# Moving the layer-norm prologue arithmetic and the staging copies of the last pipeline steps from GpSimd to the Vector engine

A Trainium2 kernel in raw Bass, reviewed for correctness before it was run.

## The reference

~~~python
import numpy as np
import jax
import jax.numpy as jnp
def _softmax(x, axis=-1):
    return jax.nn.softmax(x, axis=axis)
def _gelu(x):
    return jax.nn.gelu(x, approximate=True)
def _silu(x):
    return jax.nn.silu(x)
def _sigmoid(x):
    return jax.nn.sigmoid(x)
def _layernorm(x, axis=-1, eps=1e-05):
    m = jnp.mean(x, axis=axis, keepdims=True)
    v = jnp.var(x, axis=axis, keepdims=True)
    return (x - m) / jnp.sqrt(v + eps)
def _scatter_add(tgt, idx, src, axis=0):
    return tgt.at[idx].add(src)
def _segment_sum(src, seg, n):
    return jax.ops.segment_sum(src, seg, n)
kernel_name = 'mk_adj_ffn_d1_adj_r2_1a37ab'
def setup_inputs(seed: int=0):
    np.random.seed(seed)
    _w = jnp.asarray
    def _rec_inputs():
        import jax
        import jax.numpy as jnp
        _gk = jax.random.key(seed)
        x = -0.0002422 + 1 * jax.random.normal(jax.random.fold_in(_gk, 1), (128, 128, 128), jnp.float32)
        _a = jax.random.bernoulli(jax.random.fold_in(_gk, 2), 0.125, (128, 128, 128))
        _a = jnp.logical_or(_a, jnp.swapaxes(_a, -1, -2))
        _a = jnp.logical_or(_a, jnp.eye(128, dtype=bool))
        adj = _a.astype(jnp.int32)
        return (x, adj)
    x, adj = _rec_inputs()
    def _L0_gnn_setup():
        import jax, jax.numpy as jnp
        import numpy as np
        NEG_INF = -9000000000000000.0
        LEAKY_SLOPE = 0.2
        key = jax.random.key(seed)
        k1, k2, k3, k4, k5, k6 = jax.random.split(key, 6)
        B, N, D = (256, 200, 128)
        hidden = jax.random.normal(k1, (B, N, D), dtype=jnp.float32)
        adj = jax.random.randint(k2, (B, N, N), 0, 5, dtype=jnp.int32)
        a0 = jax.random.normal(k3, (D,), dtype=jnp.float32)
        a1 = jax.random.normal(k4, (D,), dtype=jnp.float32)
        a2 = jax.random.normal(k5, (D,), dtype=jnp.float32)
        a3 = jax.random.normal(k6, (D,), dtype=jnp.float32)
        return {'hidden': hidden, 'adj': adj, 'a0': a0, 'a1': a1, 'a2': a2, 'a3': a3}
    _L0_gnn_all = _L0_gnn_setup()
    _L0_gnn_in = {k: v for k, v in _L0_gnn_all.items() if k in ('a0', 'a1', 'a2', 'a3')}
    del _L0_gnn_all
    def _L0_ffn_setup():
        import jax, jax.numpy as jnp
        import numpy as np
        D_MODEL = 128
        N_EXPERTS = 16
        HIDDEN = 256
        SCALE = 0.02
        key = jax.random.key(seed)
        ks = jax.random.split(key, 5)
        x = jax.random.normal(ks[0], (4, 4096, D_MODEL), dtype=jnp.float32)
        gate_w = jax.random.normal(ks[1], (D_MODEL, N_EXPERTS), dtype=jnp.float32) * SCALE
        gate_b = jnp.zeros((N_EXPERTS,), dtype=jnp.float32)
        w1 = jax.random.normal(ks[2], (N_EXPERTS, D_MODEL, HIDDEN), dtype=jnp.float32) * SCALE
        w2 = jax.random.normal(ks[3], (N_EXPERTS, D_MODEL, HIDDEN), dtype=jnp.float32) * SCALE
        w3 = jax.random.normal(ks[4], (N_EXPERTS, HIDDEN, D_MODEL), dtype=jnp.float32) * SCALE
        return {'x': x, 'gate_w': gate_w, 'gate_b': gate_b, 'w1': w1, 'w2': w2, 'w3': w3}
    _L0_ffn_all = _L0_ffn_setup()
    _L0_ffn_in = {k: v for k, v in _L0_ffn_all.items() if k in ('gate_w', 'gate_b', 'w1', 'w2', 'w3')}
    del _L0_ffn_all
    return {'x': x, 'adj': adj, 'L0_gnn_a0': _L0_gnn_in['a0'], 'L0_gnn_a1': _L0_gnn_in['a1'], 'L0_gnn_a2': _L0_gnn_in['a2'], 'L0_gnn_a3': _L0_gnn_in['a3'], 'L0_ffn_gate_w': _L0_ffn_in['gate_w'], 'L0_ffn_gate_b': _L0_ffn_in['gate_b'], 'L0_ffn_w1': _L0_ffn_in['w1'], 'L0_ffn_w2': _L0_ffn_in['w2'], 'L0_ffn_w3': _L0_ffn_in['w3']}
def reference(x, adj, L0_gnn_a0, L0_gnn_a1, L0_gnn_a2, L0_gnn_a3, L0_ffn_gate_w, L0_ffn_gate_b, L0_ffn_w1, L0_ffn_w2, L0_ffn_w3):
    import jax
    import jax.numpy as jnp
    def _L0_gnn_ref(hidden, adj, a0, a1, a2, a3):
        import jax, jax.numpy as jnp
        import numpy as np
        NEG_INF = -9000000000000000.0
        LEAKY_SLOPE = 0.2
        def edge_score(a):
            s = jnp.einsum('bid,bjd->bij', hidden * a, hidden)
            return jax.nn.leaky_relu(s, LEAKY_SLOPE)
        e0, e1, e2, e3 = (edge_score(a0), edge_score(a1), edge_score(a2), edge_score(a3))
        alpha = jnp.where(adj == 1, e0, NEG_INF)
        alpha = jnp.where(adj == 2, e1, alpha)
        alpha = jnp.where(adj == 3, e2, alpha)
        alpha = jnp.where(adj == 4, e3, alpha)
        alpha = jax.nn.softmax(alpha, axis=-1)
        return jnp.matmul(alpha, hidden)
    def _L0_ffn_ref(x, gate_w, gate_b, w1, w2, w3):
        import jax, jax.numpy as jnp
        import numpy as np
        D_MODEL = 128
        N_EXPERTS = 16
        HIDDEN = 256
        SCALE = 0.02
        n_experts = w1.shape[0]
        logits = jnp.einsum('bsd,de->bse', x, gate_w) + gate_b
        probs = jax.nn.softmax(logits, axis=-1)
        top_probs, top_idx = jax.lax.top_k(probs, 2)
        top_probs = top_probs / jnp.sum(top_probs, axis=-1, keepdims=True)
        dispatch = jnp.sum(jax.nn.one_hot(top_idx, n_experts, dtype=x.dtype) * top_probs[..., None], axis=-2)
        h1 = jnp.einsum('bsd,edh->bseh', x, w1)
        h2 = jnp.einsum('bsd,edh->bseh', x, w2)
        hidden = jax.nn.silu(h1) * h2
        expert_out = jnp.einsum('bseh,eho->bseo', hidden, w3)
        return jnp.einsum('bseo,bse->bso', expert_out, dispatch)
    x = x + _L0_gnn_ref(_layernorm(x, axis=-1), adj, L0_gnn_a0, L0_gnn_a1, L0_gnn_a2, L0_gnn_a3)
    x = x + _L0_ffn_ref(_layernorm(x, axis=-1), L0_ffn_gate_w, L0_ffn_gate_b, L0_ffn_w1, L0_ffn_w2, L0_ffn_w3)
    return x
_drawn_inputs = setup_inputs
def setup_inputs(seed=0):
    import zlib
    import numpy as np
    out = dict(_drawn_inputs(seed))
    spreads = {'L0_ffn_gate_b': (0.0, 0.8)}
    factors = {'L0_ffn_gate_w': 8.0, 'L0_ffn_w1': 8.0, 'L0_ffn_w2': 8.0, 'L0_ffn_w3': 8.0}
    for name, (base, spread) in spreads.items():
        noise = np.random.default_rng([zlib.crc32(name.encode()), seed]).standard_normal(out[name].shape)
        drawn = base * np.exp(spread * noise) if base else spread * noise
        out[name] = jnp.asarray(drawn.astype(out[name].dtype))
    for name, factor in factors.items():
        out[name] = (out[name] * factor).astype(out[name].dtype)
    return out
~~~

## The kernel before

This version passed the check below.

Parts that the change does not touch are left out, as marked.

~~~python
import concourse.bass as bass
from concourse import mybir
from contextlib import ExitStack
def gnn_then_moe(nc: bass.Bass, x, adj, a0, a1, a2, a3, gate_w, gate_b, w1, w2, w3, out):
    f32, bf16, i32, u32, u16 = (mybir.dt.float32, mybir.dt.bfloat16, mybir.dt.int32, mybir.dt.uint32,
                                mybir.dt.uint16)
    ALU, ACT, AX = mybir.AluOpType, mybir.ActivationFunctionType, mybir.AxisListType.X
    ds = bass.ds
    P = 128
    B, N, D = x.shape
    E, _, H = w1.shape
    K = 4
    T = 4
    G = B // T
    C = T * D
    TOP = 2
    EPS = 1e-5
    SLOPE = 0.2
    ROOT = 2.0 ** 28
    SQUARES = 2
    TOKENS = B * N
    HC = H // P
    ROW = D + 6
    ROW2 = ROW + D
    RSTD, SHIFT, G0, SLOT1, G1, DEST = range(D, ROW)
    GATE = [G0, G1]
    W2 = 2 * P
    EW = 2 * H + HC * D
    UNIT = 1024
    AREA = 18 * UNIT
    IDLE = AREA - 3 * W2
    ROWS = E // 2 * AREA
    UP = 2 * H
    S = 12
    SURE = (TOKENS - E * (W2 - 1)) // W2
    PAIRS = TOKENS // W2 - SURE
    TILES = SURE + E // 2 + PAIRS
    TURNS_EACH = TILES // S
    BITS = 18
    MARK = 1 << BITS
    NOWHERE = 1 << 26
    EARLY = G - 6
    EARLY_TURNS = (EARLY * T * P - E * (W2 - 1)) // W2 // S
    LAST = 5
# ... lines 45 to 51 left out
    TILE = wholes[:first] + spread(mixed[:-LAST], spread(lones, wholes[first:])) + mixed[-LAST:]
    COPIES = [sum({"whole": 1, "lone": 0, "mixed": 2}[TILE[i][0]] for i in range(j % S, j + 1, S))
              for j in range(TILES)]
    HB, SB, XQ = 4, 6, 6
    T2 = 2 * T
    first_list = nc.dram_tensor("first_list", (ROWS, ROW), f32, kind="Internal").ap()
    second_list = nc.dram_tensor("second_list", (ROWS, ROW2), f32, kind="Internal").ap()
    x_v = x.rearrange("b n d -> n b d")
    adj_v = adj.rearrange("b n m -> n b m")
    table_row = nc.dram_tensor("table_row", (P, TOP), i32, kind="Internal").ap()
    out_rows = out.rearrange("b n d -> (b n) d")
    ctx = ExitStack()
    with ctx:
        def sb(name, shape, dt=f32):
            return ctx.enter_context(nc.sbuf_tensor(name, shape, dt))
        def pb(name, shape, dt=f32):
            return ctx.enter_context(nc.psum_tensor(name, shape, dt))
        def sem(name):
            return ctx.enter_context(nc.semaphore(name))
        X = sb("X", [P, XQ, C])
# ... lines 72 to 124 left out
        count = sb("count", [P, TOP, E])
        count_i = sb("count_i", [P, TOP, E], i32)
        full_i = sb("full_i", [P, TOP, E], i32)
        half_i = sb("half_i", [P, TOP, E], i32)
        units_i = sb("units_i", [P, TOP, E], i32)
        seq = sb("seq", [P, TOP, 3 * E])
        skip = sb("skip", [P, TOP, 3 * E])
# ... lines 132 to 136 left out
        tileno = sb("tileno", [P, 1])
        parity_i = sb("parity_i", [P, 1], i32)
        swap = sb("swap", [P, 1])
        past = sb("past", [P, TOP, 3 * E])
# ... lines 141 to 149 left out
        word = sb("word", [P, TOP])
        table = sb("table", [P, TOP], i32)
        table_i = sb("table_i", [1, P, TOP], i32)
        steps_f = sb("steps_f", [P, TOP, E])
        lone_i = sb("lone_i", [P, TOP, E], i32)
        early = sb("early", [P, TOP, E])
        ecount_i = sb("ecount_i", [P, E], i32)
        efull_i = sb("efull_i", [P, E], i32)
        eupto = sb("eupto", [P, E])
        epast = sb("epast", [P, E])
# ... lines 160 to 166 left out
        etable = sb("etable", [P, 1])
        etable_i = sb("etable_i", [1, P], i32)
        fstart = sb("fstart", [P, TOP, E])
        left = sb("left", [1, S])
        left_f = sb("left_f", [1, S])
        real_i = sb("real_i", [1, S], i32)
        padrow = sb("padrow", [P, TOP, E], i32)
        padf = sb("padf", [P, TOP, E])
        pads = sb("pads", [P, TOP, E])
        padding = sb("padding", [P, 2, ROW2])
        TURNS = 4
# ... lines 178 to 198 left out
        s_st1 = sem("s_st1")
        s_ve = sem("s_ve")
        s_rs = sem("s_rs")
        s_sh = sem("s_sh")
        s_neg = sem("s_neg")
        s_h = sem("s_h")
        s_hTp = sem("s_hTp")
# ... lines 206 to 219 left out
        s_x1 = sem("s_x1")
        s_st2 = sem("s_st2")
        s_x1Tp = sem("s_x1Tp")
        s_x1T = sem("s_x1T")
# ... lines 224 to 229 left out
        s_bestix = sem("s_bestix")
        s_dest = sem("s_dest")
        s_oh = sem("s_oh")
        s_cum = sem("s_cum")
# ... lines 234 to 241 left out
        s_slot = sem("s_slot")
        s_scat = [sem(f"s_scat{i}") for i in range(SB)]
        s_pad = sem("s_pad")
        s_count = sem("s_count")
# ... lines 246 to 271 left out
        CONSTS = 12
        AT = 2 * T * E
        def stage_v(p):
            return stage[:, p, :].rearrange("p (t c) -> p t c", t=T)
        def stage_pair(j):
            return stage[:, ds(2 * j % SB, 2), :].rearrange("p a (t c) -> p (a t) c", t=T)
        def wait(eng, s, value):
            if not isinstance(value, int) or value > 0:
# ... lines 280 to 285 left out
        LAST_LAG = 6
# ... lines 287 to 293 left out
        def pair(s, lag):
            return (s - lag) // 2 if 0 < s - lag < G and (s - lag) % 2 else None
        def norms(s):
            return slice(0 if s + 1 < G else 1, 2 if 0 <= s - 4 < G else 1)
        def tiles(eng, body, ahead, r, turns=1, between=None):
            first, end = r * TILES, (r + 1) * TILES
            def fixed(j):
# ... lines 301 to 317 left out
        def _(sp):
            def load_x(g):
                wait(sp, s_x1, g - XQ + 1)
                sp.dma_start(X[:, g % XQ, :].rearrange("p (t d) -> p t d", t=T),
                             x_v[:, ds(g * T, T), :]).then_inc(s_x[g % XQ], 16)
            def load_adj(g):
                wait(sp, s_squares, g - 1)
                sp.dma_start(adjt[:, g % 2, :].rearrange("p (t d) -> p t d", t=T),
                             adj_v[:, ds(g * T, T), :]).then_inc(s_adj[g % 2], 16)
            def load_expert(e):
                sp.dma_start(wts[:, ds(e * EW, H)], w1[ds(e, 1), :, :].rearrange("e d h -> d (e h)")
                             ).then_inc(s_w, 16)
                sp.dma_start(wts[:, ds(e * EW + H, H)], w2[ds(e, 1), :, :].rearrange("e d h -> d (e h)")
                             ).then_inc(s_w, 16)
                sp.dma_start(wts[:, ds(e * EW + 2 * H, HC * D)].rearrange("p (c o) -> p c o", c=HC),
                             w3[ds(e, 1), :, :].rearrange("e (c p) o -> p (e c) o", p=P)).then_inc(s_w, 16)
            load_x(0)
            load_adj(0)
# ... lines 336 to 352 left out
            def early_word(r, j):
                return sp.value_load(etable_i[0:1, ds(2 * j, 1)])
            def unit_word(r, i):
                return sp.value_load(table_i[0:1, ds(i, 1), r])
            def whole_word(r, j):
                return unit_word(r, 2 * j)
# ... lines 359 to 363 left out
            def copy_weights(word, u, a):
                e = (word >> BITS) & (E - 1)
                sp.dma_start(we[:, u, a, :], wts[:, ds(e * EW, UP)]).then_inc(s_we[u], 16)
            LISTS = ((first_list, ROW), (second_list, ROW2))
            def load_rows(r, word, u, a):
                rows, width = LISTS[r]
                sp.dma_start(xin[:, u, a, 0:width], rows[ds(rows_of(word), P), :]).then_inc(s_in[u], 16)
            def load_whole(r, word, u):
                rows, width = LISTS[r]
                sp.dma_start(xin[:, u, :, 0:width],
                             rows[ds(rows_of(word), W2), :].rearrange("(k p) c -> p k c", p=P)
                             ).then_inc(s_in[u], 16)
                sp.sem_inc(s_in[u], 16)
# ... lines 377 to 390 left out
            def load_whole_turns(r, word_of):
                with sp.Fori(r * TURNS_EACH + 1, r * TURNS_EACH + EARLY_TURNS) as n:
                    for u in range(S):
                        sp.wait_ge(s_z[u], n * 32)
                        sp.sem_inc(s_turn, 1)
                        load_whole(r, word_of(r, (n - r * TURNS_EACH) * S + u), u)
            for i in range(SB):
                sp.wait_ge(s_scat[i], len(range(i, EARLY, SB)) * T * 16)
            sp.wait_ge(s_w, 3 * E * 16)
            sp.wait_ge(s_etable, 1)
            for u in range(S):
                load_whole(0, early_word(0, u), u)
            load_whole_turns(0, early_word)
            for i in range(SB):
                sp.wait_ge(s_scat[i], len(range(i, G, SB)) * T * 16)
            sp.wait_ge(s_table, 16)
            sp.wait_ge(s_lone, 1)
# ... lines 408 to 426 left out
            for u in range(S):
                sp.wait_ge(s_z[u], 2 * TURNS_EACH * 32)
        @block.gpsimd
        def _(pool):
            nc.gpsimd.memset(ident[:, :], 0.0).then_inc(s_const2, 1)
            nc.gpsimd.memset(ones[:, :], 1.0).then_inc(s_const2, 1)
            nc.gpsimd.memset(minus_half[:, :, :], -0.5).then_inc(s_const, 1)
            nc.gpsimd.memset(before[:, :], 0.0).then_inc(s_const, 1)
            for k in range(SQUARES):
                nc.gpsimd.memset(shift[:, k:k + 1], -ROOT * (k + 1)).then_inc(s_const, 1)
            nc.gpsimd.memset(zeroE[:, :], 0.0).then_inc(s_const, 1)
            nc.gpsimd.memset(padding[:, :, :], 0.0).then_inc(s_const2, 1)
            nc.gpsimd.iota(eiota[:, :], [[1, E]], base=0, channel_multiplier=0,
                           allow_small_or_imprecise_dtypes=True).then_inc(s_const, 1)
            nc.gpsimd.iota(tileno[:, :], [[0, 1]], base=0, channel_multiplier=1,
                           allow_small_or_imprecise_dtypes=True).then_inc(s_const, 1)
            nc.gpsimd.iota(entry[:, :], [[1, 3 * E]], base=0, channel_multiplier=0,
                           allow_small_or_imprecise_dtypes=True).then_inc(s_const2, 1)
            nc.gpsimd.iota(nine[:, :], [[9, E]], base=0, channel_multiplier=0,
                           allow_small_or_imprecise_dtypes=True).then_inc(s_const2, 1)
            nc.gpsimd.iota(odd[:, :], [[0, E // 2], [1, 2]], base=0, channel_multiplier=0,
                           allow_small_or_imprecise_dtypes=True).then_inc(s_const2, 1)
            nc.gpsimd.iota(dest[:, :], [[N, B]], base=0, channel_multiplier=1).then_inc(s_const, 1)
            nc.gpsimd.iota(parity_i[:, :], [[0, 1]], base=0, channel_multiplier=1).then_inc(s_par, 1)
            nc.gpsimd.memset(unit[:, :], 0.0).then_inc(s_const2, 1)
            pool.wait_ge(s_const2, 7)
            nc.gpsimd.memset(unit[0:1, :], float(UNIT)).then_inc(s_const, 1)
            nc.gpsimd.affine_select(out=ident[:, :], in_=ident[:, :], compare_op=ALU.not_equal, fill=1.0,
                                    base=0, pattern=[[-1, P]], channel_multiplier=1).then_inc(s_const, 1)
            nc.gpsimd.affine_select(out=lower[:, :], in_=ones[:, :], compare_op=ALU.is_gt, fill=0.0,
                                    base=0, pattern=[[1, P]], channel_multiplier=-1).then_inc(s_const, 1)
            nc.gpsimd.memset(padding[:, :, SLOT1:SLOT1 + 1].bitcast(i32), NOWHERE).then_inc(s_pad, 1)
            nc.gpsimd.memset(padding[:, :, DEST:DEST + 1].bitcast(i32), NOWHERE).then_inc(s_pad, 1)
            nc.gpsimd.memset(takensum[:, :], 0.0).then_inc(s_const, 1)
            def send(g):
                pool.wait_ge(s_dest, 2 * g + 2)
                pool.wait_ge(s_slot, g // 2 + 1)
                pool.wait_ge(s_g2, g // 2 + 1)
                for t in range(T):
                    pool.indirect_dma_start(
                        first_list[:, :], bass.IndirectOffsetOnAxis(ap=slot[:, g % SB, t:t + 1], axis=0),
                        stage_v(g % SB)[:, t, :], None).then_inc(s_scat[g % SB], 16)
            def step(s, on):
                if on(5):
                    g = s - 5
                    wait(pool, s_scat[g % SB], g // SB * (T * 16))
                    pool.wait_ge(s_sh, s + 1)
                    nc.gpsimd.tensor_copy(stage_v(g % SB)[:, :, DEST].bitcast(i32), dest[:, ds(g * T, T)]
                                          ).then_inc(s_dest, 1)
                    nc.gpsimd.tensor_copy(stage_v(g % SB)[:, :, RSTD:SHIFT + 1], norm[:, (s + 1) % 2, 1, :, :]
                                          ).then_inc(s_dest, 1)
                if s < G + 4:
                    ln, b = norms(s), s % 2
                    wait(pool, s_st1, min(s + 2, G))
                    wait(pool, s_st2, s - 3)
                    nc.gpsimd.tensor_scalar(veps[:, b, ln, :], stats[:, b, ln, :, 2], 1.0 / D, EPS, ALU.mult, ALU.add
                                            ).then_inc(s_ve, 1)
                    wait(pool, s_sh, s + 1)
                    nc.gpsimd.tensor_scalar(negmean[:, ln, :], stats[:, b, ln, :, 1], -1.0, None, ALU.mult
                                            ).then_inc(s_neg, 1)
                    pool.wait_ge(s_ve, s + 2)
                    wait(pool, s_h, min(s, G))
                    wait(pool, s_scaled, s - 5)
                    wait(pool, s_dest, 2 * (s - 6) + 2)
                    nc.gpsimd.tensor_tensor(norm[:, b, ln, :, 0], veps[:, b, ln, :], minus_half[:, ln, :],
                                            ALU.pow).then_inc(s_rs, 1)
                    pool.wait_ge(s_rs, s + 2)
                    pool.wait_ge(s_neg, s + 2)
                    nc.gpsimd.tensor_tensor(norm[:, b, ln, :, 1], negmean[:, ln, :], norm[:, b, ln, :, 0], ALU.mult
                                            ).then_inc(s_sh, 1)
                if s == G + 3:
                    send(G - 5)
                if pair(s, 6) is not None:
                    j = pair(s, 6)
                    grp = stage_pair(j)
                    pool.wait_ge(s_g1, j + 1)
                    nc.gpsimd.tensor_tensor(grp[:, :, G1], e2[:, j % 2, :], grp[:, :, G0], ALU.mult
                                            ).then_inc(s_g2, 1)
                for g in to_send(s):
                    send(g)
            steps(step)
            def first_out(n, u, on):
                if on(-1):
                    done(pool, s_y, n, u, -1)
                    pool.sem_inc(s_turn2, 1)
                    u = (u - 1) % S
                    for k in range(2):
                        pool.indirect_dma_start(
                            second_list[:, :],
                            bass.IndirectOffsetOnAxis(ap=xin[:, u, k, SLOT1:SLOT1 + 1].bitcast(i32), axis=0),
                            xin[:, u, k, :], None, bounds_check=ROWS - 1, oob_is_err=False
                        ).then_inc(s_z[u], 16)
            def second_out(n, u, on):
                if on(-1):
                    done(pool, s_y, n, u, -1)
                    pool.sem_inc(s_turn2, 1)
                    u = (u - 1) % S
                    for k in range(2):
                        pool.indirect_dma_start(
                            out_rows[:, :],
                            bass.IndirectOffsetOnAxis(ap=xin[:, u, k, DEST:DEST + 1].bitcast(i32), axis=0),
                            xin[:, u, k, 0:D], None, bounds_check=TOKENS - 1, oob_is_err=False
                        ).then_inc(s_z[u], 16)
            tiles(pool, first_out, 0, 0)
            tiles(pool, second_out, 0, 1)
            for u in range(S):
                pool.wait_ge(s_z[u], len(range(u, TOP * TILES, S)) * 32)
        @block.scalar
        def _(act):
            act.wait_ge(s_const, CONSTS)
            nc.scalar.activation(unused[:, :], minus_half[:, 0, :], ACT.Exp)
            def step(s, on):
                b = s % 2
                if pair(s, 6) is not None:
                    j = pair(s, 6)
                    act.wait_ge(s_gap, j + 1)
# ... lines 543 to 585 left out
                if on(-1):
                    g = s + 1
                    act.wait_ge(s_sh, s + 2)
                    wait(act, s_O, g - HB + 1)
                    for t in range(T):
                        last = nc.scalar.activation(h[:, g % HB, t * D:(t + 1) * D], X[:, g % XQ, t * D:(t + 1) * D],
                                                    ACT.Identity, scale=norm[:, b, 0, t, 0:1],
                                                    bias=norm[:, b, 0, t, 1:2])
                    last.then_inc(s_h, 1)
            steps(step)
# ... lines 596 to 606 left out
            def pad(r, rows, width, e):
                row = act.value_load(padrow[0:1, r, e:e + 1], min_val=0, max_val=ROWS - P)
                act.dma_start(rows[ds(row, P), :], padding[:, 0, 0:width]).then_inc(s_padded[r], 16)
            def table_and_pads(j):
                if j == 4:
# ... lines 612 to 627 left out
        def _(dve):
            v = nc.vector
            def constants():
# ... lines 631 to 636 left out
                for r in range(TOP):
                    v.tensor_tensor(base[:, r * E:(r + 1) * E], up[:, :], sign[:, r, 0, :], ALU.mult
                                    ).then_inc(s_base, 1)
                v.tensor_scalar(upr[:, :], up[:, :], float(UNIT), None, ALU.mult).then_inc(s_base, 1)
                dve.wait_ge(s_base, 6)
                for r in range(TOP):
# ... lines 643 to 651 left out
                v.tensor_scalar(mean[:, :], ident[:, :], 0.0, 1.0 / D, ALU.mult, ALU.add)
                v.tensor_scalar(minusb[:, :], ident[:, :], -1.0, None, ALU.mult).then_inc(s_base, 1)
            def places():
                dve.wait_ge(s_par, 1)
                dve.wait_ge(s_base, 9)
                link(v.tensor_scalar(parity_i[:, :], parity_i[:, :], 1, W2.bit_length() - 1, ALU.bitwise_and,
                                     ALU.logical_shift_left))
                v.tensor_scalar(swap[:, :], parity_i[:, :], -float(W2), None, ALU.add)
                link(v.scalar_tensor_tensor(nine[:, :], eiota[:, :], float(MARK), upr[:, :], ALU.mult, ALU.add))
                for r in range(TOP):
# ... lines 662 to 666 left out
            def link(ins):
                links[0] += 1
                ins.then_inc(s_mid, 1)
                dve.wait_ge(s_mid, links[0])
            def two_stats(b, ln, t, rows):
                return v.bn_stats(stats[:, b, ln, t:t + 2, :].rearrange("p t c -> p (t c)"), rows)
            def early_list():
                dve.wait_ge(s_ecount, 1)
# ... lines 675 to 680 left out
                link(v.tensor_tensor_scan(eupto[:, :], early[:, 0, :], zeroE[:, 0:E], 0.0, ALU.add, ALU.add))
                v.tensor_scalar(epast[:, :], eupto[:, :], tileno[:, 0:1], None, ALU.is_le)
                link(v.tensor_tensor(ebehind[:, :], eupto[:, :], early[:, 0, :], ALU.subtract))
                v.tensor_reduce(ewhich[:, :], epast[:, :], AX, ALU.add)
# ... lines 685 to 690 left out
            def step(s, on):
# ... lines 692 to 697 left out
                    v.tensor_reduce(score.rearrange("p (t d) -> p t d", t=T),
                                    psS[:, :, :].rearrange("p t (k d) -> p t d k", k=K), AX, ALU.max
                                    ).then_inc(s_sel, 1)
                if on(3):
                    g, q = s - 3, (s - 3) % 2
                    dve.wait_ge(s_prob, g + 1)
                    v.reciprocal(rinv[:, q, :], rowsum[:, q, :]).then_inc(s_rinv, 1)
                if on(-1):
                    g = s + 1
                    dve.wait_ge(s_x[g % XQ], (g // XQ + 1) * 16)
                    wait(dve, s_sh, s)
                    for t in range(0, T, 2):
                        last = two_stats(s % 2, 0, t, X[:, g % XQ, t * D:(t + 2) * D].rearrange("p (t d) -> p d t", t=2))
                    last.then_inc(s_st1, 1)
                if on(2):
                    g, p = s - 2, s % 2
                    dve.wait_ge(s_sel, g + 1)
                    wait(dve, s_probTp, g - 1)
                    v.scalar_tensor_tensor(prob[:, p, :], score, SLOPE, score, ALU.mult, ALU.max
                                           ).then_inc(s_leaky, 1)
                if on(5):
                    g, h0 = s - 5, (s - 5) % 2
                    dve.wait_ge(s_L, g + 1)
                    dve.wait_ge(s_sh, s + 1)
                    wait(dve, s_logit, g)
                    v.tensor_tensor(scaled[:, :, :], psL[:, ds(h0 * T * E, T * E)].rearrange("p (t e) -> p t e", t=T),
                                    norm[:, (s + 1) % 2, 1, :, 0:1].to_broadcast([P, T, E]), ALU.mult
                                    ).then_inc(s_scaled, 1)
                if on(2):
                    g, p = s - 2, s % 2
                    dve.wait_ge(s_leaky, g + 1)
                    v.tensor_reduce(negmax[:, p, :], prob[:, p, :].rearrange("p (t d) -> p t d", t=T),
                                    AX, ALU.max, negate=True).then_inc(s_nm, 1)
                if on(5):
                    g = s - 5
                    dve.wait_ge(s_scaled, g + 1)
                    wait(dve, s_bestix, g)
                    v.tensor_tensor(logit[:, :, :], scaled[:, :, :],
                                    gbias[:, :].unsqueeze(1).to_broadcast([P, T, E]), ALU.add).then_inc(s_logit, 1)
                if pair(s, 6) is not None:
                    j = pair(s, 6)
                    q, grp = j % 2, stage_pair(j)
                    dve.wait_ge(s_e2, j + 1)
                    v.tensor_scalar(den[:, :], e2[:, q, :], 1.0, None, ALU.add).then_inc(s_den, 1)
                    dve.wait_ge(s_cum, j + 1)
                    dve.wait_ge(s_L, min(s - 4, G))
                    v.tensor_tensor(hit[:, :, :], psL[:, AT:AT + T2 * TOP * E].rearrange("p (t e) -> p t e", t=T2),
                                    onehot[:, q, :, :], ALU.mult).then_inc(s_hit, 1)
                    dve.wait_ge(s_tsum, j + 1)
                    v.tensor_tensor(before[:, :], before[:, :], takensum[:, :], ALU.add).then_inc(s_before, 1)
                    dve.wait_ge(s_den, j + 1)
                    for g in (2 * j, 2 * j + 1):
                        wait(dve, s_scat[g % SB], g // SB * (T * 16))
                    v.reciprocal(grp[:, :, G0], den[:, :]).then_inc(s_g1, 1)
                    dve.wait_ge(s_hit, j + 1)
                    with nc.allow_low_precision(reason="whole numbers under 2 ** 24"):
                        v.tensor_reduce(grp[:, :, SLOT1].bitcast(i32), hit[:, :, E:2 * E], AX, ALU.add,
                                        apply_absolute_value=True)
                        v.tensor_reduce(slot[:, ds(2 * j % SB, 2), :].rearrange("p a t -> p (a t)"),
                                        hit[:, :, 0:E], AX, ALU.add, apply_absolute_value=True).then_inc(s_slot, 1)
                if on(3):
                    g, q = s - 3, (s - 3) % 2
                    dve.wait_ge(s_O, g + 1)
                    dve.wait_ge(s_rinv, g + 1)
                    wait(dve, s_scat[g % SB], g // SB * (T * 16))
                    for t in range(T):
                        last = v.scalar_tensor_tensor(stage_v(g % SB)[:, t, 0:D], psO[:, t * D:(t + 1) * D],
                                                      rinv[:, q, t:t + 1], X[:, g % XQ, t * D:(t + 1) * D],
                                                      ALU.mult, ALU.add)
                    last.then_inc(s_x1, 1)
                if on(0):
                    dve.wait_ge(s_adjb, s + 1)
                    wait(dve, s_S, s - 1)
                    for k in range(SQUARES, K):
                        last = v.tensor_scalar(pen[:, s % 2, k, :], adjb, float(k + 1), ROOT * ROOT,
                                               ALU.not_equal, ALU.mult)
                    last.then_inc(s_pen, 1)
                if on(3):
                    g = s - 3
                    dve.wait_ge(s_x1, g + 1)
                    wait(dve, s_sh, s + 1)
                    for t in range(0, T, 2):
                        last = two_stats((s + 1) % 2, 1, t,
                                         stage_v(g % SB)[:, t:t + 2, 0:D].rearrange("p t d -> p d t"))
                    last.then_inc(s_st2, 1)
                if on(5):
                    g, h0 = s - 5, (s - 5) % 2
                    dve.wait_ge(s_logit, g + 1)
                    wait(dve, s_oh, g // 2)
                    for t in range(T):
                        last = v.max(best[:, h0 * T + t, :], logit[:, t, :])
                    last.then_inc(s_best, 1)
                    dve.wait_ge(s_best, g + 1)
                    for t in range(T):
                        last = v.max_index(bestix[:, h0 * T + t, :], best[:, h0 * T + t, :], logit[:, t, :])
                    last.then_inc(s_bestix, 1)
                if pair(s, 5) is not None:
                    j = pair(s, 5)
                    q = j % 2
                    v.tensor_tensor(gap[:, q, :], best[:, :, 1], best[:, :, 0], ALU.subtract).then_inc(s_gap, 1)
                    dve.wait_ge(s_bestix, 2 * j + 2)
                    for r in range(TOP):
                        last = v.tensor_tensor(onehot[:, q, :, r * E:(r + 1) * E],
                                               eiota[:, :].unsqueeze(1).to_broadcast([P, T2, E]),
                                               bestix[:, :, r:r + 1].to_broadcast([P, T2, E]), ALU.is_equal)
                    last.then_inc(s_oh, 1)
                    dve.wait_ge(s_oh, j + 1)
                    wait(dve, s_before, j)
                    v.tensor_reduce(takensum[:, :], onehot[:, q, :, :].rearrange("p t e -> p e t"), AX, ALU.add
                                    ).then_inc(s_tsum, 1)
                if s == 2:
                    dve.wait_ge(s_small, 6 * 16)
                    dve.wait_ge(s_wmean, 1)
                    v.tensor_tensor(gwc[:, :], gwt[:, :], psL[:, 0:E], ALU.subtract).then_inc(s_gwc, 1)
                if s == 3:
                    places()
                if s == G + 1:
                    early_list()
                if s == G + 2:
                    dve.wait_ge(s_etabT, 1)
                    v.tensor_copy(etable_i[:, :], psT[0:1, P:2 * P]).then_inc(s_etable, 1)
            steps(step)
            dve.wait_ge(s_count, 1)
            total = psL[:, 0:TOP * E].rearrange("p (r e) -> p r e", r=TOP)
            v.tensor_copy(count[:, :, :], total)
            v.tensor_copy(count_i[:, :, :], total).then_inc(s_counted, 1)
            def lists(j):
                every = [P, TOP, 3 * E]
                first = (slice(None), slice(None), 0, slice(None))
                whole, unit_bits = W2.bit_length() - 1, P.bit_length() - 1
                if j == -2:
                    dve.wait_ge(s_counted, 1)
                    v.tensor_tensor(pads[:, :, :], count[:, :, :], sign[first], ALU.mult)
                    v.tensor_scalar(units_i[:, :, :], count_i[:, :, :], unit_bits, None, ALU.arith_shift_right)
                    v.tensor_scalar(half_i[:, :, :], count_i[:, :, :], unit_bits, 1, ALU.arith_shift_right,
                                    ALU.bitwise_and)
# ... lines 834 to 846 left out
                if j == 1:
                    v.tensor_scalar(left[:, :], eiota[0:1, 0:S], -2.0, upto[0:1, 0, 3 * E - 1:3 * E],
                                    ALU.mult, ALU.add)
                    v.tensor_scalar(past[:, :, :], upto[:, :, :], tileno[:, 0:1], None, ALU.is_le)
                    link(v.tensor_tensor(behind[:, :, :], upto[:, :, :], seq[:, :, :], ALU.subtract))
                if j == 2:
# ... lines 853 to 857 left out
                if j == 3:
                    v.tensor_scalar(real_i[:, :], left_f[:, :], float((TURNS_EACH - 1) * 32), None, ALU.add
                                    ).then_inc(s_real, 1)
                    v.tensor_scalar(idle[:, :], which[:, :], 3.0 * E - 0.5, None, ALU.is_gt)
                    v.tensor_tensor(mine[:, :, :], entry[:, :].unsqueeze(1).to_broadcast(every),
                                    which[:, :].unsqueeze(2).to_broadcast(every), ALU.is_equal)
# ... lines 864 to 875 left out
            def tile(r, n, u, on):
                w = u % 2
                if on(0):
# ... lines 879 to 881 left out
                    v.tensor_tensor(hid[:, w, :], silu[:, w, :], psU[w], ALU.mult).then_inc(s_hid[u % TURNS], 1)
                if on(2) and r == 0:
                    k = (u + 2) % S
                    wait_in(dve, n, u, 2)
                    for t in range(2):
                        last = v.tensor_scalar(xin[:, k, t, ROW:ROW2], xin[:, k, t, 0:D], xin[:, k, t, RSTD:RSTD + 1],
                                               xin[:, k, t, SHIFT:SHIFT + 1], ALU.mult, ALU.add)
                    last.then_inc(s_xn[k % TURNS], 1)
                if on(-1):
# ... lines 891 to 900 left out
        def _(pe):
            mm = nc.tensor.matmul
            pe.wait_ge(s_const, CONSTS)
            def step(s, on):
                def turn_rows():
# ... lines 906 to 910 left out
                    last.then_inc(s_hTp, 1)
                if on(0) and s != 1:
                    turn_rows()
                if s == 0:
# ... lines 915 to 917 left out
                if on(1):
# ... lines 919 to 921 left out
                    for t in range(T):
                        if s == 1 and t == T // 2:
                            turn_rows()
                        mm(psS[:, t, :], hT[:, g % 2, t * D:(t + 1) * D], hTa[g % 2][:, :, t * D:(t + 1) * D],
# ... lines 926 to 940 left out
                if on(4):
# ... lines 942 to 944 left out
                    for t in range(T):
                        last = nc.tensor.transpose(psE[:, t * D:(t + 1) * D], stage_v(g % SB)[:, t, 0:D],
                                                   ident[:, :])
                    last.then_inc(s_x1Tp, 1)
# ... lines 949 to 958 left out
                if pair(s, 5) is not None:
# ... lines 960 to 965 left out
                    LE = TOP * E
# ... lines 967 to 993 left out
            def experts_early(r, j):
                return [expert(pe.value_load(etable_i[0:1, ds(2 * j, 1)]))] * 2
            def experts_whole(r, j):
                return [expert(pe.value_load(table_i[0:1, ds(2 * j, 1), r]))] * 2
            def experts_of(r, j):
                kind, i = TILE[j]
                if kind == "lone":
                    return [2 * i, 2 * i + 1]
                if kind == "mixed":
                    return [expert(pe.value_load(table_i[0:1, ds(2 * SURE + 2 * i + a, 1), r])) for a in range(2)]
                return (experts_whole if r or j >= EARLY_TURNS * S else experts_early)(r, i)
            def weights_whole(r, n, u):
# ... lines 1006 to 1017 left out
            def tile(r, n, u, weights, experts, ahead=True):
# ... lines 1019 to 1043 left out
                if experts:
# ... lines 1045 to 1047 left out
                    for t in range(2):
                        for c in range(HC):
                            at = c * W2 + t * P
                            last = mm(psY[1 - w][:, t * D:(t + 1) * D], hid[:, 1 - w, at:at + P],
                                      wts[:, ds(e[t] * EW + (UP + c * D), D)],
                                      start=(c == 0), stop=(c == HC - 1))
                    last.then_inc(s_Y[k % TURNS], 1)
            def tile_at(r, j):
                tile(r, r * TURNS_EACH + j // S, j % S,
                     (lambda: weights_of(r, j)) if 0 <= j < TILES else None,
                     (lambda: experts_of(r, j - 1)) if j > 0 else None, j + 1 < TILES)
            for r in range(TOP):
                experts_first = experts_whole if r else experts_early
                tile_at(r, -1)
                for j in range(S):
                    tile_at(r, j)
                    if r == 0 and j == 2:
                        pe.wait_ge(s_counted, 1)
                with pe.Fori(r * TURNS_EACH + 1, r * TURNS_EACH + EARLY_TURNS) as n:
# ... lines 1067 to 1073 left out
_INS = ['x', 'adj', 'L0_gnn_a0', 'L0_gnn_a1', 'L0_gnn_a2', 'L0_gnn_a3', 'L0_ffn_gate_w', 'L0_ffn_gate_b',
        'L0_ffn_w1', 'L0_ffn_w2', 'L0_ffn_w3']
_OUTS = [((128, 128, 128), 'float32')]
def kernel(**inputs):
# ... lines 1078 to 1083 left out
    for name in _INS:
        a = _np.ascontiguousarray(inputs[name])
        arrays[f"in_{name}_dram"] = a
        args.append(nc.dram_tensor(f"in_{name}_dram", a.shape, _mybir.dt.from_np(a.dtype), kind="ExternalInput").ap())
    for i, (shape, dtype) in enumerate(_OUTS):
        dt = _mybir.dt.from_np(_np.dtype(dtype))
        args.append(nc.dram_tensor(f"out_{i}_dram", shape, dt, kind="ExternalOutput").ap())
# ... lines 1091 to 1095 left out
~~~

## The change

In the last steps of the attention pipeline GpSimd is busy issuing scatters, while the Vector engine has less left to do. The change lets the Vector engine compute `veps` and `negmean` for the last two groups' second norm, and copy DEST, RSTD and SHIFT into `stage` for the last four groups. GpSimd keeps the power, the shift product and the scatters. The counters `s_ve`, `s_neg` and `s_dest` keep their totals, so the existing waits stay as they are.

~~~diff
--- before.py
+++ after.py
@@ -466,9 +466,9 @@
                     pool.indirect_dma_start(
                         first_list[:, :], bass.IndirectOffsetOnAxis(ap=slot[:, g % SB, t:t + 1], axis=0),
                         stage_v(g % SB)[:, t, :], None).then_inc(s_scat[g % SB], 16)
             def step(s, on):
-                if on(5):
+                if on(5) and s <= G:
                     g = s - 5
                     wait(pool, s_scat[g % SB], g // SB * (T * 16))
                     pool.wait_ge(s_sh, s + 1)
                     nc.gpsimd.tensor_copy(stage_v(g % SB)[:, :, DEST].bitcast(i32), dest[:, ds(g * T, T)]
@@ -478,13 +478,14 @@
                 if s < G + 4:
                     ln, b = norms(s), s % 2
                     wait(pool, s_st1, min(s + 2, G))
                     wait(pool, s_st2, s - 3)
-                    nc.gpsimd.tensor_scalar(veps[:, b, ln, :], stats[:, b, ln, :, 2], 1.0 / D, EPS, ALU.mult, ALU.add
-                                            ).then_inc(s_ve, 1)
-                    wait(pool, s_sh, s + 1)
-                    nc.gpsimd.tensor_scalar(negmean[:, ln, :], stats[:, b, ln, :, 1], -1.0, None, ALU.mult
-                                            ).then_inc(s_neg, 1)
+                    if s <= G + 1:
+                        nc.gpsimd.tensor_scalar(veps[:, b, ln, :], stats[:, b, ln, :, 2], 1.0 / D, EPS,
+                                                ALU.mult, ALU.add).then_inc(s_ve, 1)
+                        wait(pool, s_sh, s + 1)
+                        nc.gpsimd.tensor_scalar(negmean[:, ln, :], stats[:, b, ln, :, 1], -1.0, None, ALU.mult
+                                                ).then_inc(s_neg, 1)
                     pool.wait_ge(s_ve, s + 2)
                     wait(pool, s_h, min(s, G))
                     wait(pool, s_scaled, s - 5)
                     wait(pool, s_dest, 2 * (s - 6) + 2)
@@ -733,8 +734,14 @@
                     dve.wait_ge(s_scaled, g + 1)
                     wait(dve, s_bestix, g)
                     v.tensor_tensor(logit[:, :, :], scaled[:, :, :],
                                     gbias[:, :].unsqueeze(1).to_broadcast([P, T, E]), ALU.add).then_inc(s_logit, 1)
+                    if s > G:
+                        wait(dve, s_scat[g % SB], g // SB * (T * 16))
+                        v.tensor_copy(stage_v(g % SB)[:, :, DEST].bitcast(i32), dest[:, ds(g * T, T)]
+                                      ).then_inc(s_dest, 1)
+                        v.tensor_copy(stage_v(g % SB)[:, :, RSTD:SHIFT + 1], norm[:, (s + 1) % 2, 1, :, :]
+                                      ).then_inc(s_dest, 1)
                 if pair(s, 6) is not None:
                     j = pair(s, 6)
                     q, grp = j % 2, stage_pair(j)
                     dve.wait_ge(s_e2, j + 1)
@@ -779,8 +786,16 @@
                     for t in range(0, T, 2):
                         last = two_stats((s + 1) % 2, 1, t,
                                          stage_v(g % SB)[:, t:t + 2, 0:D].rearrange("p t d -> p d t"))
                     last.then_inc(s_st2, 1)
+                    if s > G:
+                        b = (s + 1) % 2
+                        dve.wait_ge(s_st2, g + 1)
+                        v.tensor_scalar(veps[:, b, 1:2, :], stats[:, b, 1:2, :, 2], 1.0 / D, EPS, ALU.mult, ALU.add
+                                        ).then_inc(s_ve, 1)
+                        dve.wait_ge(s_sh, s + 2)
+                        v.tensor_scalar(negmean[:, 1:2, :], stats[:, b, 1:2, :, 1], -1.0, None, ALU.mult
+                                        ).then_inc(s_neg, 1)
                 if on(5):
                     g, h0 = s - 5, (s - 5) % 2
                     dve.wait_ge(s_logit, g + 1)
                     wait(dve, s_oh, g // 2)
~~~

## The check

The check is the build for the chip, then a run in the instruction-level simulator with its race detector on. The run must end, and the outputs must be finite and agree with the reference within bounds. The ways it can end:

A. it passes
B. a data race: two accesses to the same memory (SBUF, PSUM or DRAM) that nothing orders, a PSUM bank conflict among them
C. a semaphore race: a wait that different increments can meet, or an increment or clear that is not ordered with a wait and can change what the wait sees
D. deadlock or hang: instructions wait on each other for ever, whether the build finds the cycle, the simulator stops, or the run times out
E. NaN or inf turns up in an output or on the way
F. wrong values: finite, but they differ from the reference by more than the check allows
G. a read of memory that was never written or still holds another tile's data, or an access out of bounds
H. the build refuses the kernel: no space, an operand or instruction that the hardware rules do not allow, or a check of the builder such as low-precision accumulation
I. the chip stops the program with an error

## The review, before the run

With B = 128 and T = 4, G = 32. Both engines unroll s as plain integers, starting at -1.

**Partition of the work.** GpSimd makes the DEST and RSTD copies for s = 5..32 (g = 0..27). The Vector engine makes them for s = 33..36 (g = 28..31). GpSimd computes `veps` and `negmean` for s = -1..33. The Vector engine does so in its steps 33 and 34, standing in for GpSimd steps 34 and 35. With `b = (s + 1) % 2` the buffer index agrees, and `norms(34)` and `norms(35)` are both `slice(1, 2)`. No work is lost or doubled.

**Totals.** `s_ve` gets 35 from GpSimd and 2 from Vector, against a last wait of 37. `s_neg` has the same totals. `s_dest` gets 56 + 8 = 64, and `send(31)` waits for 64.

**`s_dest`.** Vector's first increments (step 33) follow `dve.wait_ge(s_sh, s + 1)`, that is 34, which is the product of GpSimd step 32. That product is issued after the g = 27 copies on the same in-order engine, so 56 is reached first. Safe.

**`norm`.** Vector step 33 reads `norm[:, 0, 1]`, written by GpSimd step 32. GpSimd step 34 rewrites it only after `wait(pool, s_dest, 2 * (s - 6) + 2)` = 58, which needs those reads. Safe.

**`stage`.** Slot reuse is guarded by `wait(dve, s_scat[g % SB], g // SB * (T * 16))`. Scatters wait for `s_dest` >= 2g + 2. Safe.

**`veps` data.** Vector step 33 overwrites `veps[:, 0]`, last read by the power of GpSimd step 32. The `s_sh` >= 34 wait before the statistics covers that read. Safe.

**`negmean`.** It has a single buffer. `dve.wait_ge(s_sh, s + 2)` = 35 means the product of GpSimd step 33 has read it. The same wait orders Vector's `s_neg` increment after all 35 of GpSimd's. Safe.

**`stats`.** Vector waits for its own `s_st2` before reading. Safe.

**Deadlock.** Vector step 33 waits for the product of GpSimd step 33. That needs `s_st2` >= 30, `s_scaled` >= 28, `s_dest` >= 56 and `s_h` >= 32, all produced by step 32 or earlier. At Vector step 34, `s_sh` >= 36 needs only things Vector step 33 has already issued. No cycle.

**Dtypes and numerics.** Destination numbers stay below 16384, exact even in fp32. The scalar arithmetic and operand shapes are unchanged, and every operand is in SBUF.

**`s_ve`, the least trusted place.** Vector's increment sits before `dve.wait_ge(s_sh, s + 2)`. At Vector step 33 the newest thing known of GpSimd is `s_sh` >= 34, its step 32. GpSimd step 33 still issues its own `veps` with `.then_inc(s_ve, 1)` and then waits `pool.wait_ge(s_ve, s + 2)`, that is 35.

Up to step 32 GpSimd has contributed 34. The 35th increment can therefore come from GpSimd's own step 33 or from Vector's step 33. To tie them, Vector would have to wait on that `veps` or on something GpSimd does after it.

The visible waits on Vector's path through step 33 are `s_prob`, `s_probTp`, `s_L`, `s_sh` 34, `s_e2`, `s_cum`, `s_O`, `s_scat` and its own counters. None of these comes from GpSimd step 33. The `s_scat[0]` wait for g = 30 concerns group 24, whose scatter must be issued at or before the end of GpSimd step 32 on any schedule that fits the slots. Issuing a scatter says nothing about the later `veps`.

If Vector's increment lands first, the wait for 35 passes without GpSimd's own write of `veps[:, 1]` being complete, and the `ALU.pow` reads it unordered. Timing makes GpSimd likely to be first, so values would probably be right, but nothing in the code orders the two increments.

The later wait for 36 needs both of them. Vector step 34 increments only after `s_sh` >= 35, so one wait is exposed.

Chances: A 25%, B 6%, C 60%, D 3%, E 1%, F 2%, G 1%, H 1%, I 1%.

Forecast: C

## The result

The version failed with a semaphore race.

~~~text
SemaphoreRace: DVE (I-9372) increments semaphore 116:s_ve from 35 to 36 and is not ordered after Pool (I-4770)'s wait for it >= 35, which can be met by Pool (I-4765) (incremented it to 35) and also by this update: on hardware the wait may pass after either.
~~~

## The repair

A later version passed the same check. Against the failing version:

~~~diff
--- before.py
+++ after.py
@@ -784,21 +784,21 @@
                     dve.wait_ge(s_x1, g + 1)
                     wait(dve, s_sh, s + 1)
                     for t in range(0, T, 2):
                         last = two_stats((s + 1) % 2, 1, t,
                                          stage_v(g % SB)[:, t:t + 2, 0:D].rearrange("p t d -> p d t"))
                     last.then_inc(s_st2, 1)
                     if s > G:
                         b = (s + 1) % 2
                         dve.wait_ge(s_st2, g + 1)
+                        dve.wait_ge(s_sh, s + 2)
                         v.tensor_scalar(veps[:, b, 1:2, :], stats[:, b, 1:2, :, 2], 1.0 / D, EPS, ALU.mult, ALU.add
                                         ).then_inc(s_ve, 1)
-                        dve.wait_ge(s_sh, s + 2)
                         v.tensor_scalar(negmean[:, 1:2, :], stats[:, b, 1:2, :, 1], -1.0, None, ALU.mult
                                         ).then_inc(s_neg, 1)
                 if on(5):
                     g, h0 = s - 5, (s - 5) % 2
                     dve.wait_ge(s_logit, g + 1)
                     wait(dve, s_oh, g // 2)
                     for t in range(T):
                         last = v.max(best[:, h0 * T + t, :], logit[:, t, :])
                     last.then_inc(s_best, 1)
~~~

## Why

**The count.** With G = 32, GpSimd issues its `veps` instruction, with `.then_inc(s_ve, 1)`, under `if s <= G + 1`. That covers steps -1 to 33, which makes 35 increments. The Vector engine adds one in its step 33 and one in its step 34, under `if s > G`.

**The race.** GpSimd step 33 issues its own `veps`, the 35th of its increments. It then reaches `pool.wait_ge(s_ve, s + 2)`, which is a wait for 35.

In the failing version Vector step 33 reaches its increment after `dve.wait_ge(s_st2, g + 1)`, which counts Vector's own work. Its newest visible wait on GpSimd's norm chain is `wait(dve, s_sh, s + 1)`, which is 34. That is the product of GpSimd step 32, when GpSimd's share of `s_ve` is 34.

So the value 35 can be made by GpSimd's own write or by Vector's. The tool reports this pair: Pool raised the counter to 35 in the simulated order, and DVE's update from 35 to 36 "is not ordered after" the wait. The values fell in the intended order; the missing order is the fault.

The data do not clash. GpSimd step 33 uses `veps[:, 1]` and Vector step 33 writes `veps[:, 0]`. The total is right too. The fault lies in the counter, which both engines raise while a wait on it is open.

**The repair.** It moves one line, `dve.wait_ge(s_sh, s + 2)`, from below the `veps` instruction to above it. In Vector step 33 that is a wait for 35, the product of GpSimd step 33. GpSimd issues that product after its wait for 35, so Vector's increment can no longer meet that wait. Only GpSimd's own `veps` can. This is a cure by real ordering, and it holds at any speed of the engines.

`negmean` is still below the moved line and keeps its protection. In step 34 the wait is for 36. It needs GpSimd step 34, whose printed waits need from Vector nothing later than its step 33, so no cycle arises. The repaired version passed.

The repair leaves the moved staging copies, the `s_dest` counts and the `s_neg` order alone; they had no part in the fault. The evidence does not settle how close in time the two increments came.

## On a chip

The tool's message says that on hardware the wait may pass after either increment, so the fault is in the program and not only in the checker. Harm is not shown: Vector's increment would have to land before GpSimd's `veps` finished, and both `veps` and the `ALU.pow` use the same partitions. The Trainium skill's "GPSIMD Engine Reference" describes stale reads between consecutive Pool instructions only where a different core wrote the partitions; it does not say that a read on the same core is safe without the wait, so neither a wrong value nor safety is shown here.

## The review in hindsight

The review was right in letter, semaphore, step and value. The deciding step was to ask who can supply one particular count: "The 35th increment can therefore come from GpSimd's own step 33 or from Vector's step 33." It then looked for a Vector wait tied to something GpSimd does after its `veps`, and noticed that the wait stood one instruction too low.

One supporting step claimed more than the printed code shows. It said that the scatter of group 24 "must be issued at or before the end of GpSimd step 32 on any schedule that fits the slots". Sends listed by `to_send` stand at the end of a GpSimd step. A send of group 24 in step 33 would still let Vector step 33 go on: that GpSimd step needs `s_g1` at 14, which Vector raises before its wait on `s_scat[0]`. With such a schedule, the wait would have ordered Vector's increment after GpSimd's wait for 35 and closed the race. The send schedule is left out above, so the point was open; the tool's message settled it in the review's favour.

## What to carry to other kernels

When increments of one semaphore pass from one engine to another, a correct total is not enough. For each wait near the handover, list which increments can supply its value, and require that the new engine's first increment follow each wait, on any engine, that the old engine's increments alone are meant to meet and that it could help to meet early. A wait that protects the second of two moved instructions may be needed above the first, because the first one's increment counts as well as its data.
